# A change to a kernel

A Trainium2 kernel in raw Bass. Each change is traced through the code before it is run; then its result is given, and at the end why.

## The kernel

This version passes the check below. Parts that the changes do not touch are left out, as marked.

~~~python
import concourse.bass as bass
from concourse import mybir
from contextlib import ExitStack
def kernel_body(
    nc: bass.Bass,
    x: bass.AP,
    src: bass.AP,
    dst: bass.AP,
    edge_attr: bass.AP,
    edge_type: bass.AP,
    edge_weight: bass.AP,
    W1n: bass.AP,
    b1n: bass.AP,
    W2n: bass.AP,
    b2n: bass.AP,
    W1e: bass.AP,
    b1e: bass.AP,
    W2e: bass.AP,
    b2e: bass.AP,
    res_w: bass.AP,
    dp_scale: bass.AP,
    gamma: bass.AP,
    beta: bass.AP,
    rel_basis: bass.AP,
    w_comp: bass.AP,
    h_bias: bass.AP,
    out: bass.AP,
):
# ... lines 29 to 34 left out
    P = 128
    N, F = x.shape
    E, DE = edge_attr.shape
    R, B = w_comp.shape
    H = W1n.shape[1]
    SLOPE, EPS = 0.1, 1e-5
    assert F == 64 and H == P and DE * 4 == P and B == 4 and 2 * F == P
    NB = -(-N // P)
    LAST_ROWS = N - (NB - 1) * P
    PAIRS = NB // 2
    assert NB == 2 * PAIRS and PAIRS % 2 == 1
    J = 4
    ST = P * J
    FULL = E // ST
    TAIL_P = (E - FULL * ST) // J
    assert TAIL_P * J == E - FULL * ST and 0 < TAIL_P < P
    GROUP = 5
    BODY = 2 * GROUP
    BODIES = FULL // BODY
    assert FULL == BODY * BODIES
    TILES = FULL + 1
    CH = 7
    CHUNKS = NB // CH
    assert CH * CHUNKS == NB and CH * F <= 512
    RC = FULL // P
    R_REST = FULL - RC * P
    node_table = nc.dram_tensor("node_table", (NB * P, F), f32, kind="Internal").ap()
    node_table2 = nc.dram_tensor("node_table2", (NB * P, F), f32, kind="Internal").ap()
# ... lines 63 to 70 left out
    with ctx:
# ... lines 72 to 75 left out
        def sem(name):
            return ctx.enter_context(nc.semaphore(name))
        x_sb = sb("x_sb", [P, NB, F])
        acc0 = sb("acc0", [P, NB + 1, F])
        acc1 = sb("acc1", [P, 2, (NB + 1) * P])
        work = sb("work", [P, NB * F])
        xt_all = work[:, :].rearrange("p (b f) -> p b f", f=F)
        scaled = work[:, 0 : 2 * J * B * F].rearrange("p (r j b f) -> p r j b f", r=2, j=J, b=B)
        work_i = work[:, :].bitcast(i32)
        at_w = 2 * J * B * F
        is_rel = work[:, at_w : at_w + GROUP * J * R].rearrange("p (e r) -> p e r", r=R)
        at_w += GROUP * J * R
        coef_terms = work[:, at_w : at_w + GROUP * J * B * R].rearrange("p (e b r) -> p e b r", b=B, r=R)
        at_w += GROUP * J * B * R
# ... lines 90 to 96 left out
        assert at_w + 2 * CH * F <= NB * F
        dst_rows = work_i[:, 0 : RC * ST].rearrange("p (c e) -> p c e", c=RC)
        dst_rows_r = work_i[0:R_REST, RC * ST : (RC + 1) * ST]
        dst_rows_t = work_i[0:1, (RC + 1) * ST : (RC + 1) * ST + TAIL_P * J]
        at_w = (RC + 2) * ST
        b2e_parts = work[0:1, at_w : at_w + 3 * J * F // 2].bitcast(bf16).rearrange(
            "o (t j f) -> o t j f", t=3, j=J)
        rows = sb("rows", [P, BODY, J, F])
        attr = sb("attr", [P, 2, GROUP, J * DE])
        src_ix = sb("src_ix", [P, 2, GROUP * J], i32)
        dst_ix = sb("dst_ix", [P, 2, GROUP * J], i32)
        GJ = GROUP * J
        attr_flat = attr[:, :, :, :].rearrange("p h s k -> p (h s k)")
        etype = attr_flat[:, 0 : 2 * GJ].bitcast(i32).rearrange("p (h e) -> p h e", h=2)
        enorm = attr_flat[:, 2 * GJ : 4 * GJ].rearrange("p (h e) -> p h e", h=2)
        coef = attr_flat[:, 4 * GJ : (4 + 2 * B) * GJ].rearrange("p (h e b) -> p h e b", h=2, b=B)
        rel = sb("rel", [P, 2, GROUP, J])
# ... lines 114 to 119 stand in the diff
        ident = sb("ident", [P, P])
        iota_i = work_i[:, NB * F - P : NB * F]
        iota_f = sb("iota_f", [P, R])
        W1n_d = sb("W1n_d", [P, 2, H])
        W2n_s = sb("W2n_s", [H, F])
        b1n_c = sb("b1n_c", [H, 1])
        b1n_low = sb("b1n_low", [H, 1])
        b2n_r = sb("b2n_r", [P, F])
        W1e_d = sb("W1e_d", [P, 2, P])
        W2e_d = sb("W2e_d", [P, P])
        b1e_c = sb("b1e_c", [P, 1])
        b1e_low = sb("b1e_low", [P, 1])
        b2e_f = sb("b2e_f", [1, F])
        b2e_res = sb("b2e_res", [1, F])
        b2e_up = sb("b2e_up", [1, F])
        b2e_3 = sb("b2e_3", [3, J * F], bf16)
        ones_3 = sb("ones_3", [3, P], bf16)
        gamma_r = sb("gamma_r", [P, F])
        beta_r = sb("beta_r", [P, F])
        hbias_r = sb("hbias_r", [P, F])
        res_c = sb("res_c", [P, 1])
        dp_c = sb("dp_c", [P, 1])
        scale_c = sb("scale_c", [P, 1])
        basis = sb("basis", [P, 2, F])
        wcomp_r = sb("wcomp_r", [P, R, B])
        RCH = RC + 2
# ... lines 146 to 156 left out
        at_w += CHUNKS - 1
        is_below = work[0:1, at_w : at_w + BODIES * (CHUNKS - 1)].rearrange("o (i c) -> o i c", c=CHUNKS - 1)
        mask_hi = sb("mask_hi", [P, TILES], bf16)
        mask_lo = sb("mask_lo", [P, TILES], bf16)
        part_i = sb("part_i", [P, 1], i32)
        part_f = sb("part_f", [P, 1])
        final = sb("final", [1, BODIES], i32)
        final_f = sb("final_f", [1, BODIES + 1])
        norm_stats = sb("norm_stats", [P, 2, CH])
        mean = norm_stats[:, 0, :]
        var = norm_stats[:, 1, :]
        ps_T = pb("ps_T", [P, P])
        ps_z = pb("ps_z", [P, 512])
        ps_o = [pb(f"ps_o{k}", [P, 512]) for k in range(2)]
        ps_agg = [pb(f"ps_agg{k}", [P, 512]) for k in range(2)]
# ... lines 172 to 179 stand in the diff
        s_b2e = sem("s_b2e")
        s_b2e3 = sem("s_b2e3")
        s_setup = sem("s_setup")
        s_spans = sem("s_spans")
        s_bcast = sem("s_bcast")
        s_control = sem("s_control")
        s_dve = sem("s_dve")
        node_staged = sem("node_staged")
        node_T = sem("node_T")
        node_copied = sem("node_copied")
        node_mm1 = sem("node_mm1")
        node_low = sem("node_low")
        node_hid = sem("node_hid")
        node_mm2 = sem("node_mm2")
        node_out = sem("node_out")
        table_ready = sem("table_ready")
# ... lines 196 to 222 left out
        normed = [sem(f"normed{l}") for l in range(2)]
        chunk_summed = sem("chunk_summed")
        block_copied = sem("block_copied")
        block_transformed = sem("block_transformed")
        block = ctx.enter_context(nc.Block())
        def tile_of(i, u):
            return i * BODY + u
        def slot_of(u):
            return u % BODY
        def half_of(u):
            return (u % BODY) // GROUP
        def uses(i, u):
            return i + (u // BODY) + 1
        def finish_chunks(engine, done, limit, k, finish):
            engine.reg_load(limit, final[0:1, bass.ds(k, 1)])
# ... lines 238 to 288 stand in the diff
            sp.dma_start(
                dst_rows_r, dst[RC * P * ST : FULL * ST].rearrange("(p e) -> p e", e=ST)
            ).then_inc(s_rows, 16)
# ... lines 292 to 297 stand in the diff
                sp.dma_start(
                    src_ix[:, h, :].rearrange("p (s j) -> p s j", j=J), grouped(src)[g]
                ).then_inc(src_loaded[l][h], 16)
                sp.dma_start(
                    dst_ix[:, h, :].rearrange("p (s j) -> p s j", j=J), grouped(dst)[g]
                ).then_inc(dst_loaded[l][h], 16)
                if l == 0:
                    sp.dma_start(attr[:, h, :, :], attr_groups[g]).then_inc(attr_loaded[h], 16)
                else:
                    sp.dma_start(
                        etype[:, h, :].rearrange("p (s j) -> p s j", j=J), grouped(edge_type)[g]
                    ).then_inc(type_loaded[h], 16)
                    sp.dma_start(
                        enorm[:, h, :].rearrange("p (s j) -> p s j", j=J), grouped(weight_flat)[g]
                    ).then_inc(norm_loaded[h], 16)
# ... lines 313 to 319 left out
                    sp.dma_start(enorm[0:TAIL_P, 0, 0:J], rest(weight_flat)).then_inc(norm_loaded[0], 16)
            done, limit = (sp.alloc_register(f"sp_{n}") for n in ("done", "limit"))
            table2_chunks = node_table2.rearrange("(c b p) f -> c p b f", c=CHUNKS, p=P)
            out_chunks = out[0 : (CHUNKS - 1) * CH * P, :].rearrange("(c b p) f -> c p b f", b=CH, p=P)
            def store_chunk(l, c):
                sp.wait_ge(normed[l], c + 1)
                sp.dma_start(
                    (table2_chunks, out_chunks)[l][c], x_sb[:, bass.ds(c * CH, CH), :]
                ).then_inc((table2_ready, s_out)[l], 16)
            def layer_loads(l):
                sp.reg_mov(done, 0)
                with sp.Fori(0, BODIES - 1) as i:
                    for h in range(2):
                        sp.wait_ge(msg_ready[l], i * BODY + (h + 1) * GROUP)
                        load_group(l, h, i * 2 + (2 + h))
# ... lines 335 to 340 stand in the diff
            with sp.Fori(0, PAIRS // 2) as i:
                sp.wait_ge(node_out, i * 2 + 2)
                sp.dma_start(table_v[i], xt_all[:, bass.ds(i * 4, 4), :]).then_inc(table_ready, 16)
            sp.wait_ge(node_out, PAIRS)
            sp.dma_start(
                node_table[(NB - 2) * P :, :].rearrange("(b p) f -> p b f", p=P), xt_all[:, NB - 2 :, :]
            ).then_inc(table_ready, 16)
            layer_loads(0)
            sp.wait_ge(msg_ready[0], TILES)
            for h in range(2):
                load_group(1, h, h)
            finish_chunks(sp, done, limit, BODIES - 1, lambda c: store_chunk(0, c))
            store_chunk(0, CHUNKS - 1)
            layer_loads(1)
            finish_chunks(sp, done, limit, BODIES - 1, lambda c: store_chunk(1, c))
            sp.wait_ge(normed[1], CHUNKS)
            lo, hi = (CHUNKS - 1) * CH, NB - 1
            sp.dma_start(
                out[lo * P : hi * P, :].rearrange("(b p) f -> p b f", p=P), x_sb[:, lo:hi, :]
            ).then_inc(s_out, 16)
            sp.dma_start(out[hi * P : N, :], x_sb[0:LAST_ROWS, hi, :]).then_inc(s_out, 16)
            sp.wait_ge(s_out, 16 * (CHUNKS + 1))
        @block.gpsimd
        def _(pool):
            nc.gpsimd.memset(W1n_d[:], 0.0).then_inc(s_zero, 1)
            nc.gpsimd.memset(W1e_d[:], 0.0).then_inc(s_zero, 1)
            nc.gpsimd.memset(W2e_d[:], 0.0).then_inc(s_zero, 1)
            nc.gpsimd.memset(x_sb[:, NB - 1, :], 0.0).then_inc(s_zero, 1)
            nc.gpsimd.memset(ident[:], 0.0).then_inc(s_pool, 1)
            nc.gpsimd.iota(iota_i, pattern=[[1, P]], base=0, channel_multiplier=0).then_inc(s_pool, 1)
            nc.gpsimd.iota(part_i[:], pattern=[[0, 1]], base=0, channel_multiplier=1).then_inc(s_pool, 1)
            pool.wait_ge(s_pool, 3)
            nc.gpsimd.affine_select(
                out=ident[:], in_=ident[:], compare_op=ALU.not_equal, fill=1.0, base=0,
                pattern=[[-1, P]], channel_multiplier=1,
# ... lines 376 to 394 stand in the diff
                table = (node_table, node_table2)[l]
                if slot_used is not None:
                    pool.wait_ge(msg_ready[l], slot_used)
                if (u % GROUP) == 0:
                    pool.wait_ge(src_loaded[l][half_of(u)], uses(i, u) * 16)
                pool.sem_inc(gathers_begun, 1)
                for j in range(J):
                    col = (u % GROUP) * J + j
                    nc.gpsimd.indirect_dma_start(
                        rows[:, slot_of(u), j, :], None, table,
                        bass.IndirectOffsetOnAxis(ap=src_ix[:, half_of(u), col : col + 1], axis=0),
                    ).then_inc(gathered[l][slot_of(u)], 16)
            for l in range(2):
                ready, count = ((table_ready, 16 * NODE_STORES), (table2_ready, 16 * CHUNKS))[l]
                pool.wait_ge(ready, count)
                for u in range(BODY):
                    gather(l, 0, u)
                with pool.Fori(1, BODIES) as i:
                    for u in range(BODY):
                        gather(l, i, u, i * BODY + (u + 1 - BODY))
# ... lines 415 to 438 stand in the diff
            def edge_lower(i, u):
                act.wait_ge(mm1_done, tile_of(i, u) + 1)
                nc.scalar.activation(
                    low[:, 0, :], ps_z[:, 0 : 2 * P], ACT.Identity, bias=b1e_low[:], scale=SLOPE
                ).then_inc(low_ready, 1)
            def step(i, u, last=TILES):
                if last is None or i * BODY + u + 2 < TILES:
                    edge_lower(i, u + 2)
                if last is None or i * BODY + u + 3 < TILES:
                    edge_copy(i, u + 3)
            done, limit = (act.alloc_register(f"act_{n}") for n in ("done", "limit"))
            def root(count):
                act.wait_ge(var_ready, count)
                nc.scalar.activation(var, var, ACT.Sqrt).then_inc(std_ready, 1)
            def finish0(c):
                for norm in range(2):
                    root(c * 2 + (norm + 1))
            def finish1(c):
                for b in range(CH):
# ... lines 458 to 461 left out
                    nodes = bass.ds(c * (CH * P) + b * P, P)
                    nc.scalar.copy(
                        hid[:, b % 2, :].rearrange("p (q n) -> p q n", q=2), acc1[:, :, nodes]
# ... lines 465 to 473 left out
            with act.Fori(0, BODIES - 1) as i:
# ... lines 475 to 480 left out
            finish0(CHUNKS - 1)
            act.reg_mov(done, 0)
            with act.Fori(0, BODIES) as i:
                finish_chunks(act, done, limit, i, finish1)
            finish1(CHUNKS - 1)
        @block.vector
        def _(dve):
            steps = [0]
            def link(ins):
                steps[0] += 1
                ins.then_inc(s_dve, 1)
                dve.wait_ge(s_dve, steps[0])
            dve.wait_ge(s_pool, 3)
            for k in range(2):
                nc.vector.tensor_copy(ps_iota[:, k * P : (k + 1) * P], iota_i)
# ... lines 496 to 502 stand in the diff
                part = b2e_parts[:, t, :, :]
                link(nc.vector.tensor_copy(part, rest_of[:].rearrange("o (j f) -> o j f", j=1).to_broadcast([1, J, F])))
                if t < 2:
                    link(nc.vector.tensor_copy(b2e_up[:], b2e_parts[:, t, 0, :]))
# ... lines 507 to 513 stand in the diff
                link(nc.vector.tensor_reduce(spans_i[0:1, RC + 1, v : v + 1], dst_rows_t, axis=AX.X, op=op))
            link(nc.vector.tensor_copy(spans[:], spans_i[:]))
# ... lines 516 to 521 stand in the diff
            link(nc.vector.tensor_copy(turn_i, ps_agg[0][:, 0:TILES]))
            link(nc.vector.tensor_scalar(block_i, turn_i[0:1, :], 7, None, ALU.logical_shift_right))
            link(nc.vector.tensor_scalar(turn_i, turn_i, P - 1, None, ALU.bitwise_and))
            link(nc.vector.tensor_copy(turn, turn_i))
            nc.vector.tensor_copy(control[:, :, 2], block_i)
            link(nc.vector.tensor_scalar(control[:, :, 1], turn[0:1, :], -1.0, float(P), ALU.mult, ALU.add))
            link(nc.vector.tensor_reduce(
                final_f[:, 0:BODIES], base[0:1, 0:FULL].rearrange("o (i u) -> o i u", u=BODY), axis=AX.X, op=ALU.min))
            link(nc.vector.tensor_copy(final_f[:, BODIES:], base[0:1, FULL:]))
            step = 1
            while step < BODIES + 1:
                n = BODIES + 1 - step
                link(nc.vector.tensor_tensor(later_least[:, 0:n], final_f[:, 0:n], final_f[:, step:], ALU.min))
                link(nc.vector.tensor_copy(final_f[:, 0:n], later_least[:, 0:n]))
                step *= 2
            link(nc.vector.tensor_scalar(chunk_ends, ps_iota[0:1, 0 : CHUNKS - 1], float(CH * P), float(CH * P), ALU.mult, ALU.add))
            link(nc.vector.tensor_tensor(
                is_below,
                final_f[:, 1:].rearrange("o (i c) -> o i c", c=1).to_broadcast([1, BODIES, CHUNKS - 1]),
                chunk_ends.rearrange("o (i c) -> o i c", i=1).to_broadcast([1, BODIES, CHUNKS - 1]),
                ALU.is_ge))
            link(nc.vector.tensor_reduce(later_least[:, 0:BODIES], is_below, axis=AX.X, op=ALU.add))
            link(nc.vector.memset(later_least[:, BODIES - 1 : BODIES], CHUNKS - 1))
            link(nc.vector.tensor_copy(final[:], later_least[:, 0:BODIES]))
# ... lines 546 to 571 stand in the diff
            )
            k_reg, x_done = (dve.alloc_register(f"dve_{n}") for n in ("k", "x_done"))
            def span_of(l, i, u):
                ring = u % 2
                regs, cols = (
                    ([further[ring], rotation[ring], first_block[ring]], slice(0, 3)),
                    ([further[ring], window[ring]], slice(0, 2)),
                )[l]
                dve.reg_load(regs, control[0:1, bass.ds(tile_of(i, u), 1), cols].rearrange("p o v -> p (o v)"))
            def relative(l, i, u):
                h = half_of(u)
                dve.wait_ge(dst_loaded[l][h], uses(i, u) * 16)
                s = tile_of(i, u)
                nc.vector.tensor_tensor(
                    rel[:, h, :, :],
                    dst_ix[:, h, :].rearrange("p (s j) -> p s j", j=J),
                    base[:, bass.ds(s, GROUP)].rearrange("p (s o) -> p s o", o=1).to_broadcast([P, GROUP, J]),
# ... lines 589 to 591 left out
            def relative_tail(l):
# ... lines 593 to 595 left out
                nc.vector.tensor_tensor(
                    rel[0:TAIL_P, 0, 0, :],
                    dst_ix[0:TAIL_P, 0, 0:J],
                    base[0:TAIL_P, FULL : FULL + 1].to_broadcast([TAIL_P, J]),
# ... lines 600 to 602 left out
            def one_hot(l, o, r, ring):
                at = bass.ds(dve.snap(rotation[ring]), P) if l == 0 else slice(0, P)
                return nc.vector.tensor_tensor(
                    o,
                    ps_iota[:, at].rearrange("p (o n) -> p o n", o=1).to_broadcast([P, J, P]),
                    r.rearrange("p (j o) -> p j o", o=1).to_broadcast([P, J, P]),
                    ALU.is_equal,
                )
            def add_window(l, s, ring, k, bank):
                if l == 1:
                    w = dve.snap(window[ring])
                    a = acc1[:, :, bass.ds(w + k * P, P)]
                    return nc.vector.tensor_tensor(
                        a, a, bank[:, 0 : 2 * P].rearrange("p (q n) -> p q n", q=2), ALU.add)
                first = dve.snap(first_block[ring])
                for b, mask in enumerate((mask_hi, mask_lo)):
                    a = acc0[:, bass.ds(first + k + b, 1), :].rearrange("p o f -> p (o f)")
                    last = nc.vector.scalar_tensor_tensor(
                        a, bank[:, 0:F], mask[:, bass.ds(s, 1)], a, ALU.mult, ALU.add)
                return last
            def add_sums(l, i, u, bank, last=False):
                if last:
# ... lines 625 to 645 left out
            def edge_hidden(i, u):
                dve.wait_ge(low_ready, tile_of(i, u) + 1)
                nc.vector.scalar_tensor_tensor(
                    hid[:, 0, :], ps_z[:, 0 : 2 * P], b1e_c[:], low[:, 0, :], ALU.add, ALU.max
                ).then_inc(hid_ready, 1)
            def message(i, u):
                dve.wait_ge(gathered[0][slot_of(u)], uses(i, u) * ALL_GATHERS)
                dve.wait_ge(mm2_done, tile_of(i, u) + 1)
                nc.vector.tensor_tensor(
                    msg[:, u % 2, :, :].rearrange("p j f -> p (j f)"),
                    ps_o[u % 2][:, 0 : J * F],
                    rows[:, slot_of(u), :, :].rearrange("p j f -> p (j f)"),
                    ALU.mult,
                ).then_inc(msg_ready[0], 1)
            def prepare0(i, u, tail=False):
                span_of(0, i, u)
                if tail:
                    relative_tail(0)
                elif u % GROUP == 0:
                    relative(0, i, u)
                main_one_hot(0, i, u)
                message(i, u)
            def step0(i, u, last=None):
                if last is None or u + 1 <= last:
                    prepare0(i, u + 1, tail=(last is not None and u + 1 == last))
                if last is None or u + 2 <= last:
                    edge_hidden(i, u + 2)
# ... lines 673 to 679 stand in the diff
            STEPS0, STEPS1 = 18, 9
            def over_features(ap):
                return ap.rearrange("p (b o) -> p b o", o=1).to_broadcast([P, CH, F])
            def over_blocks(ap):
                return ap.rearrange("p (o f) -> p o f", o=1).to_broadcast([P, CH, F])
            def in_chunk(c, l):
                taken = [0]
                def link_c(ins):
                    taken[0] += 1
                    ins.then_inc(chunk_steps, 1)
                    first = c * STEPS0 if l == 0 else c * STEPS1 + CHUNKS * STEPS0
                    dve.wait_ge(chunk_steps, first + taken[0])
                return link_c, taken
            def layer_norm(link_c, count, target):
                link_c(nc.vector.tensor_reduce(mean, centred, axis=AX.X, op=ALU.add))
# ... lines 695 to 697 left out
                link_c(nc.vector.tensor_reduce(var, squares, axis=AX.X, op=ALU.add))
                nc.vector.tensor_scalar(var, var, 1.0 / F, EPS, ALU.mult, ALU.add).then_inc(var_ready, 1)
# ... lines 700 to 702 left out
            def finish0(c):
                link_c, taken = in_chunk(c, 0)
                x_c = x_sb[:, bass.ds(c * CH, CH), :]
                link_c(nc.vector.scalar_tensor_tensor(
                    centred, acc0[:, bass.ds(c * CH, CH), :], scale_c[:], x_c, ALU.mult, ALU.add))
                link_c(layer_norm(link_c, c * 2 + 1, centred))
                link_c(nc.vector.tensor_tensor(centred, centred, over_blocks(gamma_r[:]), ALU.mult))
                link_c(nc.vector.tensor_tensor(centred, centred, over_blocks(beta_r[:]), ALU.add))
                link_c(nc.vector.tensor_tensor(centred, centred, x_c, ALU.add))
                link_c(layer_norm(link_c, c * 2 + 2, x_c))
                assert taken[0] == STEPS0, taken
                dve.sem_inc(normed[0], 1)
            def finish1(c):
# ... lines 716 to 718 left out
                link_c(nc.vector.tensor_tensor(
                    centred, ps_o[0][:, 0 : CH * F].rearrange("p (b f) -> p b f", f=F), over_blocks(hbias_r[:]), ALU.add))
                x_c = x_sb[:, bass.ds(c * CH, CH), :]
                link_c(nc.vector.scalar_tensor_tensor(centred, centred, 0.0, x_c, ALU.max, ALU.add))
                link_c(layer_norm(link_c, c + (2 * CHUNKS + 1), x_c))
                dve.sem_inc(normed[1], 1)
                assert taken[0] == STEPS1, taken
# ... lines 726 to 730 left out
            with dve.Fori(0, BODIES - 1) as i:
# ... lines 732 to 735 left out
            for u in range(BODY + 1):
                step0(BODIES - 1, u, last=BODY)
# ... lines 738 to 740 left out
            def coefficients(i, u, rows_p=P, cols=GROUP * J):
                h = half_of(u)
                dve.wait_ge(type_loaded[h], uses(i, u) * 16)
                link_l(nc.vector.tensor_tensor(
                    is_rel,
                    etype[:, h, :].rearrange("p (e o) -> p e o", o=1).to_broadcast([P, GROUP * J, R]),
                    iota_f[:].rearrange("p (o r) -> p o r", o=1).to_broadcast([P, GROUP * J, R]),
                    ALU.is_equal))
                dve.wait_ge(norm_loaded[h], uses(i, u) * 16)
                link_l(nc.vector.tensor_tensor(
                    is_rel, is_rel,
                    enorm[:, h, :].rearrange("p (e o) -> p e o", o=1).to_broadcast([P, GROUP * J, R]),
                    ALU.mult))
                link_l(nc.vector.tensor_tensor(
                    coef_terms,
                    is_rel.rearrange("p e (o r) -> p e o r", o=1).to_broadcast([P, GROUP * J, B, R]),
                    wcomp_r[:].rearrange("p r b -> p b r").rearrange("p (o b) r -> p o b r", o=1).to_broadcast([P, GROUP * J, B, R]),
                    ALU.mult))
                link_l(nc.vector.tensor_reduce(coef[:, h, :, :], coef_terms, axis=AX.X, op=ALU.add))
# ... lines 760 to 765 left out
            def scale_rows(i, u, ring):
                dve.wait_ge(gathered[1][slot_of(u)], uses(i, u) * ALL_GATHERS)
                h, at = half_of(u), (u % GROUP) * J
                nc.vector.tensor_tensor(
                    scaled[:, ring, :, :, :],
                    rows[:, slot_of(u), :, :].rearrange("p j (o f) -> p j o f", o=1).to_broadcast([P, J, B, F]),
                    coef[:, h, at : at + J, :].rearrange("p j (b o) -> p j b o", o=1).to_broadcast([P, J, B, F]),
# ... lines 773 to 783 left out
            def add_supertile1(i, u, last=False):
                add_sums(1, i, u, ps_agg[u % 2], last)
# ... lines 786 to 790 left out
            with dve.Fori(0, BODIES - 1) as i:
                for u in range(BODY):
                    span_of(1, i, u)
                    prepare1(i, u + 1)
                    add_supertile1(i, u)
                dve.wait_ge(added[1], i * BODY + (BODY + 1))
                finish_chunks(dve, done, limit, i, finish1)
            for u in range(BODY + 1):
                span_of(1, BODIES - 1, u)
                if u < BODY:
                    prepare1(BODIES - 1, u + 1, tail=(u + 1 == BODY))
                add_supertile1(BODIES - 1, u, u == BODY)
            dve.wait_ge(added[1], TILES + 1)
            finish_chunks(dve, done, limit, BODIES - 1, finish1)
            finish1(CHUNKS - 1)
# ... lines 806 to 811 stand in the diff
                    rows_c = (P, R_REST, 1)[max(0, c - RC + 1)]
                    at = FULL if c == RCH - 1 else c * P
                    last = nc.tensor.matmul(
                        ps_agg[v][:, at : at + rows_c],
                        spans[0:rows_c, c, v : v + 1].to_broadcast([rows_c, P]),
# ... lines 817 to 856 stand in the diff
                    pe.wait_ge(attr_loaded[half_of(u)], uses(i, u) * 16)
                nc.tensor.transpose(ps_T[:], attr[:, half_of(u), u % GROUP, :], ident[:]).then_inc(
                    transposed, 1
                )
            def edge_first(i, u):
                pe.wait_ge(attr_copied, tile_of(i, u) + 1)
                for pr in range(2):
                    last = nc.tensor.matmul(
                        ps_z[:, pr * P : (pr + 1) * P], W1e_d[:, pr, :], attrT[:], start=True, stop=True
                    )
                last.then_inc(mm1_done, 1)
            def edge_second(i, u):
                pe.wait_ge(hid_ready, tile_of(i, u) + 1)
                nc.tensor.matmul(
                    ps_o[u % 2][:, 0 : J * F], ones_3[:], b2e_3[:], start=True, stop=False, skip_group_check=True
                )
                for pr in range(2):
                    last = nc.tensor.matmul(
                        ps_o[u % 2][:, pr * P : (pr + 1) * P], hid[:, 0, pr * P : (pr + 1) * P], W2e_d[:],
                        start=False, stop=(pr == 1), skip_group_check=True,
                    )
                last.then_inc(mm2_done, 1)
            def sum_by_target(l, hot, bank, ring):
                if l == 0:
                    for j in range(J):
                        last = nc.tensor.matmul(
                            bank[:, 0:F], hot[:, j, :], msg[:, ring, j, :], start=(j == 0), stop=(j == J - 1)
                        )
                    return last
                for pr in range(2):
                    for j in range(J):
                        last = nc.tensor.matmul(
                            bank[:, pr * P : (pr + 1) * P],
                            scaled[:, ring, j, 2 * pr : 2 * pr + 2, :].rearrange("p b f -> p (b f)"),
                            hot[:, j, :], start=(j == 0), stop=(j == J - 1),
                        )
                return last
            def scatter(l, i, u):
                s, ring = tile_of(i, u), u % 2
                pe.reg_load(further, control[0:1, bass.ds(s, 1), 0:1].rearrange("p o v -> p (o v)"))
                pe.wait_ge(msg_ready[l], s + 1)
                sum_by_target(l, onehot[:, ring, :, :], ps_agg[ring], ring).then_inc(scattered[l], 1)
                pe.reg_mov(k_reg, 0)
                with pe.While(lambda: pe.snap(k_reg) < pe.snap(further)):
                    pe.reg_add(k_reg, k_reg, 1)
                    pe.reg_add(x_done, x_done, 1)
                    pe.wait_ge(x_onehot_ready[l], pe.snap(x_done))
                    sum_by_target(l, onehot_x, ps_x, ring).then_inc(x_scattered[l], 1)
            def step0(i, u, last=None):
                scatter(0, i, u)
                if last is None or u + 2 <= last:
                    edge_second(i, u + 2)
                if last is None or u + 3 <= last:
                    edge_first(i, u + 3)
                if last is None or u + 4 <= last:
                    attr_transpose(i, u + 4)
# ... lines 913 to 918 stand in the diff
            attr_transpose(0, 1)
            for u in range(2):
                edge_second(0, u)
                edge_first(0, u + 1)
                attr_transpose(0, u + 2)
            with pe.Fori(0, BODIES - 1) as i:
                for u in range(BODY):
                    step0(i, u)
            for u in range(BODY + 1):
                step0(BODIES - 1, u, last=BODY)
            done, limit = (pe.alloc_register(f"pe_{n}") for n in ("done", "limit"))
            def finish1(c):
                for b in range(CH):
                    pe.wait_ge(block_copied, c * CH + (b + 1))
                    for pr in range(2):
                        last = nc.tensor.matmul(
                            ps_o[0][:, b * F : (b + 1) * F], hid[:, b % 2, pr * P : (pr + 1) * P], basis[:, pr, :],
                            start=(pr == 0), stop=(pr == 1),
                        )
                    last.then_inc(block_transformed, 1)
            pe.reg_mov(done, 0)
            pe.reg_mov(x_done, 0)
            with pe.Fori(0, BODIES - 1) as i:
# ... lines 942 to 952 left out
def kernel(**inputs):
# ... lines 954 to 968 left out
    got = tuple(r.results[0][f"out_{i}_dram"] for i in range(len(_OUTS)))
    return got[0]
~~~

## The check

Each version is built for the chip and then run in the instruction-level simulator with its race detector on. The run must end, and the outputs must be finite and agree with the reference within bounds. A version can fail by a data race, a semaphore race, a deadlock, NaN or inf, wrong values, a read of memory that it has not written, or a refusal by the build. The simulator fills memory that was never written with NaN and refuses most reads of bytes that still belong to an earlier tile.

## Change 1, to the kernel above

~~~diff
--- before.py
+++ after.py
@@ -114,6 +114,7 @@
         rel_x = sb("rel_x", [P, J])
         x_pair = rows[:, 0, :, :].rearrange("p (k b) f -> p k (b f)", k=2)
         attrT = sb("attrT", [P, P])
+        node_xT = [attrT[:], rows[:, 1, 0:2, :].rearrange("p j f -> p (j f)")]
         low = sb("low", [P, 2, 2 * P])
         hid = sb("hid", [P, 2, 2 * P])
         msg = work[:, 0 : 2 * J * F].rearrange("p (r j f) -> p r j f", r=2, j=J)
@@ -172,8 +173,11 @@
         ps_x = pb("ps_x", [P, 512])
         ps_iota = pb("ps_iota", [P, 512])
         node_z = [ps_z, ps_x]
-        s_const = sem("s_const")
+        node_psT = [ps_T, ps_agg[0]]
+        s_node_const = sem("s_node_const")
+        s_edge_const = sem("s_edge_const")
         s_x = sem("s_x")
+        s_x_rest = sem("s_x_rest")
         s_rows = sem("s_rows")
         s_pool = sem("s_pool")
         s_zero = sem("s_zero")
@@ -238,51 +242,44 @@
             with engine.While(lambda: engine.snap(done) < engine.snap(limit)):
                 finish(engine.snap(done, min_val=0, max_val=CHUNKS - 2))
                 engine.reg_add(done, done, 1)
-        def const_loads(sp):
-            n = 0
-            def ld(o, i):
-                nonlocal n
-                sp.dma_start(o, i).then_inc(s_const, 16)
-                n += 1
-            ld(W1n_d[0:F, 0, :], W1n)
-            ld(W1n_d[F:P, 1, :], W1n)
-            ld(W2n_s[:], W2n)
-            ld(b1n_c[:], b1n.rearrange("(p o) -> p o", o=1))
-            ld(b2n_r[:], b2n.rearrange("(o f) -> o f", o=1).to_broadcast([P, F]))
-            for pr in range(2):
-                for h in range(2):
-                    at = (2 * pr + h) * DE
-                    ld(W1e_d[at : at + DE, pr, h * F : h * F + F], W1e)
-            ld(W2e_d[0:F, 0:F], W2e)
-            ld(W2e_d[F:P, F:P], W2e)
-            b1e_v = b1e.rearrange("(p o) -> p o", o=1)
-            ld(b1e_c[0:F, :], b1e_v)
-            ld(b1e_c[F:P, :], b1e_v)
-            ld(b2e_f[:], b2e.rearrange("(o f) -> o f", o=1))
-            ld(gamma_r[:], gamma.rearrange("(o f) -> o f", o=1).to_broadcast([P, F]))
-            ld(beta_r[:], beta.rearrange("(o f) -> o f", o=1).to_broadcast([P, F]))
-            ld(hbias_r[:], h_bias.rearrange("(o f) -> o f", o=1).to_broadcast([P, F]))
-            ld(res_c[:], res_w.rearrange("(o f) -> o f", o=1).to_broadcast([P, 1]))
-            ld(dp_c[:], dp_scale.rearrange("(o f) -> o f", o=1).to_broadcast([P, 1]))
-            ld(basis[:], rel_basis.rearrange("(q b) i o -> (b i) q o", q=2))
-            ld(
-                wcomp_r[:].rearrange("p r b -> p (r b)"),
-                w_comp.rearrange("(o r) b -> o (r b)", o=1).to_broadcast([P, R * B]),
-            )
-            return n
-        CONST_LOADS = 21
+        def along_partitions(a):
+            return a.rearrange("(p o) -> p o", o=1)
+        def to_all(a, n):
+            return a.rearrange("(o f) -> o f", o=1).to_broadcast([P, n])
+        NODE_CONSTS = (
+            (W1n_d[0:F, 0, :], W1n),
+            (W1n_d[F:P, 1, :], W1n),
+            (b1n_c[:], along_partitions(b1n)),
+            (W2n_s[:], W2n),
+            (b2n_r[:], to_all(b2n, F)),
+            (b2e_f[:], b2e.rearrange("(o f) -> o f", o=1)),
+            (res_c[:], to_all(res_w, 1)),
+            (dp_c[:], to_all(dp_scale, 1)),
+        )
+        EDGE_CONSTS = tuple(
+            (W1e_d[(2 * pr + h) * DE : (2 * pr + h + 1) * DE, pr, h * F : h * F + F], W1e)
+            for pr in range(2) for h in range(2)
+        ) + (
+            (W2e_d[0:F, 0:F], W2e),
+            (W2e_d[F:P, F:P], W2e),
+            (b1e_c[0:F, :], along_partitions(b1e)),
+            (b1e_c[F:P, :], along_partitions(b1e)),
+            (gamma_r[:], to_all(gamma, F)),
+            (beta_r[:], to_all(beta, F)),
+            (hbias_r[:], to_all(h_bias, F)),
+            (basis[:], rel_basis.rearrange("(q b) i o -> (b i) q o", q=2)),
+            (wcomp_r[:].rearrange("p r b -> p (r b)"), to_all(w_comp.rearrange("r b -> (r b)"), R * B)),
+        )
+        CUT = 28
         NODE_STORES = PAIRS // 2 + 1
         ALL_GATHERS = 16 * J
         @block.sync
         def _(sp):
             x_main = x[0 : (NB - 1) * P, :].rearrange("(b p) f -> p b f", p=P)
-            cut = 16
-            sp.dma_start(x_sb[:, 0:cut, :], x_main[:, 0:cut, :]).then_inc(s_x, 16)
+            sp.dma_start(x_sb[:, 0:CUT, :], x_main[:, 0:CUT, :]).then_inc(s_x, 16)
             sp.wait_ge(s_zero, 4)
-            n = const_loads(sp)
-            assert n == CONST_LOADS, n
-            sp.dma_start(x_sb[:, cut : NB - 1, :], x_main[:, cut:, :]).then_inc(s_rows, 16)
-            sp.dma_start(x_sb[0:LAST_ROWS, NB - 1, :], x[(NB - 1) * P : N, :]).then_inc(s_rows, 16)
+            for o, a in NODE_CONSTS:
+                sp.dma_start(o, a).then_inc(s_node_const, 16)
             sp.dma_start(
                 dst_rows, dst[0 : RC * P * ST].rearrange("(c p e) -> p c e", c=RC, p=P)
             ).then_inc(s_rows, 16)
@@ -292,6 +289,8 @@
             sp.dma_start(
                 dst_rows_t, dst[FULL * ST : E].rearrange("(o e) -> o e", o=1)
             ).then_inc(s_rows, 16)
+            sp.dma_start(x_sb[:, CUT : NB - 1, :], x_main[:, CUT:, :]).then_inc(s_x_rest, 16)
+            sp.dma_start(x_sb[0:LAST_ROWS, NB - 1, :], x[(NB - 1) * P : N, :]).then_inc(s_x_rest, 16)
             sp.wait_ge(s_b2e, 1)
             sp.dma_start(b2e_3[:], b2e_parts.rearrange("o t j f -> o t (j f)")).then_inc(s_b2e3, 16)
             def load_group(l, h, g):
@@ -335,6 +334,8 @@
                     finish_chunks(sp, done, limit, i, lambda c: store_chunk(l, c))
                 sp.wait_ge(msg_ready[l], (BODIES - 1) * BODY + GROUP)
                 load_tail(l)
+            for o, a in EDGE_CONSTS:
+                sp.dma_start(o, a).then_inc(s_edge_const, 16)
             for h in range(2):
                 load_group(0, h, h)
             table_v = node_table[0 : (NB - 2) * P, :].rearrange("(i b p) f -> i p b f", b=4, p=P)
@@ -376,19 +377,22 @@
             ).then_inc(s_pool, 1)
             nc.gpsimd.memset(ones_3[:], 1.0).then_inc(s_pool, 1)
             def stage(q, k):
-                pool.wait_ge(s_rows, 16 * 5)
                 nc.gpsimd.tensor_copy(
                     x_pair[:, k, :], x_sb[:, bass.ds(q * 2, 2), :].rearrange("p b f -> p (b f)")
                 ).then_inc(node_staged, 1)
+            def stage_pairs(first, end):
+                with pool.Fori(first // 2, end // 2) as i:
+                    for k in range(2):
+                        pool.wait_ge(node_T, i * 2 + (k - 1))
+                        stage(i * 2 + k, k)
             pool.wait_ge(s_x, 16)
-            for q in range(3):
-                if q == 2:
-                    pool.wait_ge(node_T, 1)
-                stage(q, q % 2)
-            with pool.Fori(1, PAIRS // 2) as i:
-                for k in range(2):
-                    pool.wait_ge(node_T, i * 2 + k)
-                    stage(i * 2 + (k + 1), 1 - k)
+            for q in range(2):
+                stage(q, q)
+            stage_pairs(2, CUT // 2)
+            pool.wait_ge(s_x_rest, 16 * 2)
+            stage_pairs(CUT // 2, PAIRS - 1)
+            pool.wait_ge(node_T, PAIRS - 2)
+            stage(PAIRS - 1, 0)
             nc.gpsimd.memset(acc0[:], 0.0).then_inc(s_pool, 1)
             nc.gpsimd.memset(acc1[:], 0.0).then_inc(s_pool, 1)
             def gather(l, i, u, slot_used=None):
@@ -415,24 +419,30 @@
                 gather(l, BODIES, 0, FULL + 1 - BODY)
         @block.scalar
         def _(act):
-            act.wait_ge(s_const, 16 * CONST_LOADS)
+            act.wait_ge(s_node_const, 16 * len(NODE_CONSTS))
             nc.scalar.mul(b1n_low[:], b1n_c[:], SLOPE).then_inc(s_setup, 1)
-            nc.scalar.mul(b1e_low[:], b1e_c[:], SLOPE).then_inc(s_setup, 1)
-            act.wait_ge(s_setup, 2)
-            def node_copy(q):
+            act.wait_ge(s_setup, 1)
+            def node_copy(q, k):
                 act.wait_ge(node_T, q + 1)
-                nc.scalar.copy(attrT[:], ps_T[:]).then_inc(node_copied, 1)
+                nc.scalar.copy(node_xT[k], node_psT[k][:, 0:P]).then_inc(node_copied, 1)
             def node_lower(q, k):
                 act.wait_ge(node_mm1, q + 1)
                 nc.scalar.activation(
                     low[:, k, :], node_z[k][:, 0 : 2 * P], ACT.Identity, bias=b1n_low[:], scale=SLOPE
                 ).then_inc(node_low, 1)
-            node_copy(0)
-            with act.Fori(0, PAIRS // 2) as i:
+            node_copy(0, 0)
+            node_copy(1, 1)
+            with act.Fori(0, (PAIRS - 3) // 2) as i:
                 for k in range(2):
-                    node_copy(i * 2 + (k + 1))
                     node_lower(i * 2 + k, k)
+                    node_copy(i * 2 + (k + 2), k)
+            node_lower(PAIRS - 3, 0)
+            node_copy(PAIRS - 1, 0)
+            node_lower(PAIRS - 2, 1)
             node_lower(PAIRS - 1, 0)
+            act.wait_ge(s_edge_const, 16 * len(EDGE_CONSTS))
+            nc.scalar.mul(b1e_low[:], b1e_c[:], SLOPE).then_inc(s_setup, 1)
+            act.wait_ge(s_setup, 2)
             def edge_copy(i, u):
                 act.wait_ge(transposed, tile_of(i, u) + 1)
                 nc.scalar.copy(attrT[:], ps_T[:]).then_inc(attr_copied, 1)
@@ -496,7 +506,7 @@
             nc.vector.tensor_copy(part_f[:], part_i[:])
             nc.vector.tensor_copy(iota_f[:], iota_i[:, 0:R])
             link(nc.vector.memset(spans_i[:], 0))
-            dve.wait_ge(s_const, 16 * CONST_LOADS)
+            dve.wait_ge(s_node_const, 16 * len(NODE_CONSTS))
             link(nc.vector.tensor_tensor(scale_c[:], res_c[:], dp_c[:], ALU.mult))
             rest_of = b2e_f
             for t in range(3):
@@ -507,7 +517,7 @@
                     link(nc.vector.tensor_tensor(b2e_res[:], rest_of[:], b2e_up[:], ALU.subtract))
                     rest_of = b2e_res
             dve.sem_inc(s_b2e, 1)
-            dve.wait_ge(s_rows, 16 * 5)
+            dve.wait_ge(s_rows, 16 * 3)
             for v, op in enumerate((ALU.min, ALU.max)):
                 nc.vector.tensor_reduce(spans_i[:, 0:RC, v], dst_rows, axis=AX.X, op=op)
                 nc.vector.tensor_reduce(spans_i[0:R_REST, RC, v : v + 1], dst_rows_r, axis=AX.X, op=op)
@@ -516,6 +526,27 @@
             link(nc.vector.tensor_tensor(spans_i[:, :, 1], spans[:, :, 1], spans[:, :, 0], ALU.subtract))
             link(nc.vector.tensor_scalar(spans_i[:, :, 1], spans_i[:, :, 1], 7, None, ALU.logical_shift_right))
             nc.vector.tensor_copy(spans[:, :, 1], spans_i[:, :, 1]).then_inc(s_spans, 1)
+            def node_hidden(q, k):
+                dve.wait_ge(node_low, q + 1)
+                nc.vector.scalar_tensor_tensor(
+                    hid[:, k, :], node_z[k][:, 0 : 2 * P], b1n_c[:], low[:, k, :], ALU.add, ALU.max
+                ).then_inc(node_hid, 1)
+            def node_store(q, k):
+                dve.wait_ge(node_mm2, q + 1)
+                nc.vector.tensor_tensor(
+                    xt_all[:, bass.ds(q * 2, 2), :],
+                    ps_o[k][:, 0 : 2 * F].rearrange("p (b f) -> p b f", b=2),
+                    b2n_r[:].rearrange("p (o f) -> p o f", o=1).to_broadcast([P, 2, F]),
+                    ALU.add,
+                ).then_inc(node_out, 1)
+            dve.wait_ge(s_b2e3, 16)
+            node_hidden(0, 0)
+            with dve.Fori(0, PAIRS // 2) as i:
+                for k in range(2):
+                    node_hidden(i * 2 + (k + 1), 1 - k)
+                    node_store(i * 2 + k, k)
+            node_store(PAIRS - 1, 0)
+            dve.wait_ge(table_ready, 16 * NODE_STORES)
             dve.wait_ge(s_bcast, 1)
             nc.vector.tensor_copy(base[:], ps_agg[0][:, 0:TILES])
             nc.vector.tensor_copy(control[:, :, 0], ps_agg[1][0:1, 0:TILES])
@@ -546,26 +577,6 @@
             dve.sem_inc(s_control, 1)
             nc.vector.tensor_scalar(mask_hi[:], turn, part_f[:], None, ALU.is_le)
             link(nc.vector.tensor_scalar(mask_lo[:], turn, part_f[:], None, ALU.is_gt))
-            def node_hidden(q, k):
-                dve.wait_ge(node_low, q + 1)
-                nc.vector.scalar_tensor_tensor(
-                    hid[:, k, :], node_z[k][:, 0 : 2 * P], b1n_c[:], low[:, k, :], ALU.add, ALU.max
-                ).then_inc(node_hid, 1)
-            def node_store(q, k):
-                dve.wait_ge(node_mm2, q + 1)
-                nc.vector.tensor_tensor(
-                    xt_all[:, bass.ds(q * 2, 2), :],
-                    ps_o[k][:, 0 : 2 * F].rearrange("p (b f) -> p b f", b=2),
-                    b2n_r[:].rearrange("p (o f) -> p o f", o=1).to_broadcast([P, 2, F]),
-                    ALU.add,
-                ).then_inc(node_out, 1)
-            dve.wait_ge(s_b2e3, 16)
-            node_hidden(0, 0)
-            with dve.Fori(0, PAIRS // 2) as i:
-                for k in range(2):
-                    node_hidden(i * 2 + (k + 1), 1 - k)
-                    node_store(i * 2 + k, k)
-            node_store(PAIRS - 1, 0)
             window, further, rotation, first_block = (
                 [dve.alloc_register(f"dve_{name}{n}") for n in range(2)]
                 for name in ("window", "further", "rotation", "first_block")
@@ -673,7 +684,7 @@
                 add_sums(0, i, u, ps_agg[u % 2], last is not None and u == last)
                 extras(0, i, u)
             dve.wait_ge(s_pool, 7)
-            dve.wait_ge(table_ready, 16 * NODE_STORES)
+            dve.wait_ge(s_edge_const, 16 * len(EDGE_CONSTS))
             for l in range(2):
                 dve.sem_inc(added[l], 1)
             done, limit = (dve.alloc_register(f"dve_{n}") for n in ("done", "limit"))
@@ -806,6 +817,39 @@
         @block.tensor
         def _(pe):
             pe.wait_ge(s_pool, 5)
+            def node_transpose(q, k):
+                pe.wait_ge(node_staged, q + 1)
+                nc.tensor.transpose(node_psT[k][:, 0:P], x_pair[:, k, :], ident[:]).then_inc(node_T, 1)
+            def node_first(q, k):
+                pe.wait_ge(node_copied, q + 1)
+                for b in range(2):
+                    last = nc.tensor.matmul(
+                        node_z[k][:, b * P : (b + 1) * P], W1n_d[:, b, :], node_xT[k], start=True, stop=True
+                    )
+                last.then_inc(node_mm1, 1)
+            def node_second(q, k):
+                pe.wait_ge(node_hid, q + 1)
+                for b in range(2):
+                    last = nc.tensor.matmul(
+                        ps_o[k][:, b * F : (b + 1) * F], hid[:, k, b * P : (b + 1) * P], W2n_s[:],
+                        start=True, stop=True,
+                    )
+                last.then_inc(node_mm2, 1)
+            pe.wait_ge(s_node_const, 16 * len(NODE_CONSTS))
+            node_transpose(0, 0)
+            node_transpose(1, 1)
+            node_first(0, 0)
+            node_transpose(2, 0)
+            with pe.Fori(0, (PAIRS - 3) // 2) as i:
+                for k in range(2):
+                    node_first(i * 2 + (k + 1), 1 - k)
+                    node_transpose(i * 2 + (k + 3), 1 - k)
+                    node_second(i * 2 + k, k)
+            node_first(PAIRS - 2, 1)
+            node_second(PAIRS - 3, 0)
+            node_first(PAIRS - 1, 0)
+            node_second(PAIRS - 2, 1)
+            node_second(PAIRS - 1, 0)
             pe.wait_ge(s_spans, 1)
             for v in range(2):
                 for c in range(RCH):
@@ -817,40 +861,6 @@
                         ident[0:rows_c, 0:rows_c], start=True, stop=True,
                     )
             last.then_inc(s_bcast, 1)
-            def node_transpose(q, k):
-                pe.wait_ge(node_staged, q + 1)
-                nc.tensor.transpose(ps_T[:], x_pair[:, k, :], ident[:]).then_inc(node_T, 1)
-            def node_first(q, k):
-                pe.wait_ge(node_copied, q + 1)
-                for b in range(2):
-                    last = nc.tensor.matmul(
-                        node_z[k][:, b * P : (b + 1) * P], W1n_d[:, b, :], attrT[:], start=True, stop=True
-                    )
-                last.then_inc(node_mm1, 1)
-            def node_second(q, k):
-                pe.wait_ge(node_hid, q + 1)
-                for b in range(2):
-                    last = nc.tensor.matmul(
-                        ps_o[k][:, b * F : (b + 1) * F], hid[:, k, b * P : (b + 1) * P], W2n_s[:],
-                        start=True, stop=True,
-                    )
-                last.then_inc(node_mm2, 1)
-            pe.wait_ge(s_const, 16 * CONST_LOADS)
-            pe.wait_ge(s_x, 16)
-            node_transpose(0, 0)
-            node_first(0, 0)
-            node_transpose(1, 1)
-            with pe.Fori(0, PAIRS // 2 - 1) as i:
-                for k in range(2):
-                    node_first(i * 2 + (k + 1), 1 - k)
-                    node_transpose(i * 2 + (k + 2), k)
-                    node_second(i * 2 + k, k)
-            node_first(PAIRS - 2, 1)
-            node_transpose(PAIRS - 1, 0)
-            node_second(PAIRS - 3, 0)
-            node_first(PAIRS - 1, 0)
-            node_second(PAIRS - 2, 1)
-            node_second(PAIRS - 1, 0)
             further, k_reg, x_done = (pe.alloc_register(f"pe_{n}") for n in ("further", "k", "x_done"))
             def attr_transpose(i, u):
                 if u % GROUP == 0:
@@ -913,6 +923,7 @@
             pe.reg_mov(x_done, 0)
             pe.wait_ge(s_control, 1)
             pe.wait_ge(s_b2e3, 16)
+            pe.wait_ge(s_edge_const, 16 * len(EDGE_CONSTS))
             pe.wait_ge(node_out, PAIRS)
             attr_transpose(0, 0)
             edge_first(0, 0)
~~~

### Trace

1. The hunks, in order.
- `node_xT = [attrT[:], rows[:, 1, 0:2, :]...]` gives a second [P, 128] holder inside gather slot 1 of `rows`.
- `node_psT = [ps_T, ps_agg[0]]` gives a second transpose bank; `s_const` splits into `s_node_const` and `s_edge_const`, and `s_x_rest` is added.
- SP: constants become two tables, `cut` goes from 16 to `CUT = 28`, and the two remaining x loads move from `s_rows` to `s_x_rest`.
- SP: edge constants are issued after the b2e_3 load.
- Pool: staging becomes `stage_pairs`, with a wait on `s_x_rest` between two loops.
- ACT: setup waits, two-slot node copies, `b1e_low` after the node phase.
- DVE: `s_rows` goes from 5 to 3 loads; the node phase moves ahead of the `s_bcast` wait; the `table_ready` wait moves up and a wait on `s_edge_const` stands where it was.
- PE: the node phase moves ahead of the spans matmuls and is re-pipelined; an edge-constant wait is added.

2. Sizes. `NB == 2 * PAIRS`, PAIRS odd and CH = 7 make NB an odd multiple of 14. The layout of `work` needs at least 2048 + 896 floats against NB*64, so 42 is too small and NB is at least 70. With NB = 70, PAIRS = 35. CUT = 28 lies below NB - 1, and CUT // 2 = 14 is even. `rows[:, 1, 0:2, :]` is 2*64 = 128 contiguous floats, the shape of `attrT`. No new SBUF or PSUM is allocated.

3. Loads. `NODE_CONSTS` has 8 entries and `EDGE_CONSTS` 4 + 9 = 13, together the old 21. Both waits take `16 * len(...)`, the full totals. SP has passed `s_zero` 4 before either set, so the zero fills of `W1n_d`, `W1e_d` and `W2e_d` precede the loads. `s_rows` keeps three dst loads and DVE waits 48. `s_x_rest` has two loads and Pool waits 32. Partial completions cannot meet a full total, which agrees with the Trainium skill's DMA page on the increment of 16.

4. Does any engine read an edge constant early? DVE uses `b1e_c`, `gamma_r`, `wcomp_r` after its `s_edge_const` wait. PE waits before `attr_transpose(0, 0)` and thus before `W1e_d`, `W2e_d` and `basis`. ACT waits before the `b1e_low` multiply. The setup and the node phase need `W1n_d`, `W2n_s`, `b1n_c`, `b2n_r`, `res_c`, `dp_c` and `b2e_f`, all in the first table and all waited for by their readers. This closes.

5. Pool staging. The first two pairs use blocks 0 to 3, inside `s_x`. `stage_pairs(2, 14)` runs i = 1..6, q = 2..13, up to block 27, the last block of the first load. For q = 2 the wait is `node_T` 1, so transpose 0 has released `x_pair` slot 0; for q = 13 it is 12, so transpose 11 is done. `stage_pairs(14, 34)` runs i = 7..16, q = 14..33, after `s_x_rest`. Last, q = 34 waits for `node_T` 33, transpose 32. Every slot reuse waits for q - 1, and slot parity is right.

6. PE counts. Prologue: transposes 0, 1, 2 and first 0. The loop runs (35 - 3) // 2 = 16 trips. Trip 0: first 1, transpose 3, second 0; first 2, transpose 4, second 1. Trip 8: first 17, transpose 19, second 16; first 18, transpose 20, second 17. Trip 15: first 31, transpose 33, second 30; first 32, transpose 34, second 31. The tail gives firsts 33, 34 and seconds 32, 33, 34. Nothing is missed or repeated.

7. ACT counts. Copies 0 and 1, then lower 0..31 with copies 2..33, then lower 32, copy 34, lower 33, lower 34. All 35 of each occur, with slots equal to q % 2.

8. Can a transpose overwrite a bank ACT still reads? Transpose 3 writes `ps_agg[0]` after `node_first(1, 1)`, which waited `node_copied` 2, so copy 1 has finished. Transpose 34 follows first 32, which waited for copy 32. Can copy q + 2 overwrite an operand still being read? `node_copy(2, 0)` follows `node_lower(0, 0)`, which waited `node_mm1` 1. Copy 34 follows lower 32. Both close; they also keep PE writes and ACT reads of one bank apart, as the Trainium skill's PSUM page demands.

9. Other rings. First 2 rewrites `node_z[0]` after second 0, which waited `node_hid` 1, hence after DVE and ACT read it. First 34 follows second 32. `low` is rewritten by lower q + 2, whose first q + 2 follows `node_hid` q + 1. `hid` is rewritten after `node_store(q, k)` has waited for `node_mm2`. Second q + 2 needs `node_hid` q + 3, issued on DVE after store q, so `ps_o` is free.

10. Deadlock? First 1 needs copies 0 and 1, whose transposes precede it. Transpose 3 needs staged 4, which needs only `node_T` 2. Second 0 needs hidden 0, behind DVE's `s_b2e3` wait; SP issues that load after `s_b2e`, which DVE raises earlier. The node phase needs neither `s_spans` nor `s_bcast`. SP's stores need `node_out` alone, and DVE's `table_ready` wait follows all its stores. No cycle.

11. Does the moved node phase destroy something in `work`? `node_store` covers all of `xt_all`. The dst rows are already reduced by DVE, `iota_i` is already copied to `ps_iota` and `iota_f`, and `b2e_parts` is protected by `dve.wait_ge(s_b2e3, 16)`. Control temporaries such as `is_below` are now written after `dve.wait_ge(table_ready, 16 * NODE_STORES)`, when the stores have read `xt_all`. `spans` must now survive the node phase until PE reads it; its declaration is left out, so no finding can rest on it.

12. `ps_agg[0]` is next written by the spans matmul. PE reaches it after first 33 waited for `node_copied` 34, covering copy 33, the last ACT read of that bank. DVE reads it after `s_bcast`, and PE then holds at `s_control`. Closed.

13. `rows` slots 0 and 1 become gather targets. Pool waits for the full `table_ready`, which follows `node_out` 35 and so every transpose and first matmul. DVE's later reads of `x_sb` are ordered through Pool's `s_x_rest` wait, staging, PE, ACT and `node_low`. Closed.

14. Legality: ACT copies PSUM to SBUF, PE reads SBUF and writes PSUM within one bank, and Pool touches SBUF only. No new operand breaks a rule.

15. No fault stands in the printed lines. The riskiest new access is transposing into `ps_agg[0]`, which also carries the spans broadcast; `pe.wait_ge(node_copied, q + 1)` closes it, while `dve.wait_ge(table_ready, 16 * NODE_STORES)` closes the reuse of `work`. What remains is the unseen placement of `spans`. The forecast is a pass.

Verdict before the run: it passes the check (chance of passing: 85 in 100).

### Result

The version passed the check.

## Why change 1 passed

A near version failed with a semaphore race:

~~~text
SemaphoreRace: Pool (I-356) waits for semaphore $102 s_x >= 16, which can be met by SP (I-52) (incremented it to 16) and also by SP (I-66) (incremented it to 48): on hardware the wait may pass after either.
~~~

From that version to this one:

~~~diff
--- before.py
+++ after.py
@@ -178,4 +178,5 @@
         s_edge_const = sem("s_edge_const")
         s_x = sem("s_x")
+        s_x_rest = sem("s_x_rest")
         s_rows = sem("s_rows")
         s_pool = sem("s_pool")
@@ -289,6 +290,6 @@
                 dst_rows_t, dst[FULL * ST : E].rearrange("(o e) -> o e", o=1)
             ).then_inc(s_rows, 16)
-            sp.dma_start(x_sb[:, CUT : NB - 1, :], x_main[:, CUT:, :]).then_inc(s_x, 16)
-            sp.dma_start(x_sb[0:LAST_ROWS, NB - 1, :], x[(NB - 1) * P : N, :]).then_inc(s_x, 16)
+            sp.dma_start(x_sb[:, CUT : NB - 1, :], x_main[:, CUT:, :]).then_inc(s_x_rest, 16)
+            sp.dma_start(x_sb[0:LAST_ROWS, NB - 1, :], x[(NB - 1) * P : N, :]).then_inc(s_x_rest, 16)
             sp.wait_ge(s_b2e, 1)
             sp.dma_start(b2e_3[:], b2e_parts.rearrange("o t j f -> o t (j f)")).then_inc(s_b2e3, 16)
@@ -389,5 +390,5 @@
                 stage(q, q)
             stage_pairs(2, CUT // 2)
-            pool.wait_ge(s_x, 16 * 3)
+            pool.wait_ge(s_x_rest, 16 * 2)
             stage_pairs(CUT // 2, PAIRS - 1)
             pool.wait_ge(node_T, PAIRS - 2)
~~~

The likeliest place to break was the split load of `x_sb`. Pool starts staging on `pool.wait_ge(s_x, 16)`, which must mean that blocks 0 to 27 (`CUT = 28`) have landed. It does, because `sp.dma_start(x_sb[:, 0:CUT, :], ...)` is now the only DMA that increments `s_x`. The two later loads increment `s_x_rest`, and Pool waits for their full total, 32, before `stage_pairs(CUT // 2, PAIRS - 1)`.

In the near version all three loads incremented `s_x`. The message names Pool (I-356) waiting for 16, with I-52 raising the count to 16 and I-66 raising it to 48; I-66 is likely the `LAST_ROWS` load, the third increment. No wait on SP holds the later loads until Pool has passed its wait for 16, or until the first load has completed.

The rule is in the message, and the Trainium skill's DMA page gives the mechanism: up to 16 engines each post +1, so early completions of a later DMA can fill the count of an earlier one. Pool could then stage blocks not yet landed; that harm on a chip was not run. The wait for 48 covered all three loads; the wait for 16 was the unsafe one.

The trace in hindsight. Step 3 decided it: `s_x_rest` has two loads and a wait for 32, `s_rows` three and a wait for 48, so each wait takes a full total. It applied the right rule, but never stated that `s_x` keeps a single incrementing load; step 5 only used "inside `s_x`". Step 15 ranked the transposes into `ps_agg[0]` as riskiest, away from the place the near version failed.

Step 2's NB = 70 is the least value that the terms it counted leave open, used as an example; the real shape is not printed. Step 11 left `spans` open because its declaration is left out. The pass settles that doubt in the simulator only. Step 9's `ps_o` reuse rests on DVE order, which it did not support from a page.

To carry over. When a load is split and its first part is waited for alone, check that every later DMA that increments the semaphore of that partial wait is ordered after that wait or after the completion of the first part; sharing is safe where every wait takes the full total.
